# Macaron block: routed expert feed-forwards around light and heavy attention

A Trainium2 kernel in Tile, and a series of changes to it. Each change is traced through the code, then its result is given.

The kernel runs eight batches of 1024 tokens through a top-2 expert feed-forward, an attention block with a light windowed and a heavy routed branch, and a second expert feed-forward. Batch 0 in the first feed-forward and batch 7 in the last use `dense`, which applies all eight experts weighted by the gates; the other batches go through `rows`, `experts` and indirect gathers. The TensorEngine writes PSUM tiles taken from `bank`, `pexp` and `psim`, the vector and scalar engines evacuate them, and the intermediate results `h_a` and `h_b` live in DRAM tiles. Every instruction is first recorded as an `Op`; a draft plan estimates times and chooses an order, and a second plan emits that order under `tc.manual_schedule()`. Semaphores come from the tracked tile accesses, with explicit `waits` for the readers of the heavy scatters.

## The inputs

The reference program's inputs, by name, type and shape:

~~~text
L0_attn_x: float32 [8, 1024, 256]
L0_attn_gamma_h: float32 [256]
L0_attn_wq_h: float32 [256, 512]
L0_attn_wkv_h: float32 [256, 1024]
L0_attn_wo_h: float32 [512, 256]
L0_attn_ln_g: float32 [256]
L0_attn_ln_b: float32 [256]
L0_attn_wqkv_l: float32 [256, 1536]
L0_attn_wo_l: float32 [512, 256]
L0_attn_rt_q: float32 [256]
L0_attn_rt_kv: float32 [256]
L0_ffn_router_w: float32 [256, 8]
L0_ffn_router_b: float32 [8]
L0_ffn_W1: float32 [8, 256, 128]
L0_ffn_b1: float32 [8, 128]
L0_ffn_W2: float32 [8, 128, 256]
L0_ffn_b2: float32 [8, 256]
~~~

## The kernel

This version passes the check below. Parts that the changes do not touch are left out, as marked.

~~~python
import math
from bisect import insort
from contextlib import ExitStack
import concourse.bacc as bacc
import concourse.bass as bass
import concourse.tile as tile
from concourse import mybir
from concourse.bass import ts
from concourse.masks import make_identity
from concourse._compat import with_exitstack
from concourse.tensor_handle import Tile
F32 = mybir.dt.float32
BF16 = mybir.dt.bfloat16
F16 = mybir.dt.float16
I32 = mybir.dt.int32
AF = mybir.ActivationFunctionType
ALU = mybir.AluOpType
AX = mybir.AxisListType
PSUM = bass.MemoryType.PSUM
DRAM = bass.MemoryType.DRAM
SP = mybir.EngineType.SP
SYNC = mybir.DependencyInfo(mybir.DependencyClass.Sync, mybir.DependencyReason.DATA)
TABLES = (AF.Exp, AF.Gelu)
P = 128
B, N, D = 8, 1024, 256
NT = N // P
KD = D // P
E, FE = 8, 128
H, DH, W = 8, 64, 64
INNER = H * DH
KI = INNER // P
NSEL = 256
HALF = 512
EPS = 1e-5
MASKED = -(2.0**100)
FIRST = ((1,), (2, 3), (4, 5), (6, 7))
LAST = ((0, 1), (2, 3), (4, 5), (6,))
EARLY = (7,)
MOST = max(map(len, FIRST + LAST))
def slots(many):
    return (many * 2 * N + E * (P - 1)) // P
WROW = KD * FE + D + 1
PE, DVE, ACT, POOL, DMA = "tensor", "vector", "scalar", "gpsimd", "sync"
ENGINES = (PE, DVE, ACT, POOL, DMA)
LATE, LATE_DMA = 150, 500
SIGNAL = {PE: 45, DVE: 26, ACT: 24, POOL: 24, DMA: 17}
SWITCH = 1295
AHEAD = 40
ROUNDS, MORE = 5, 1.15
RATE = 270.0
TURN = 185
QUARTER = 29
GATE = 3413.0
def span(a):
    if not isinstance(a, bass.AP):
        return (a.name, 0, 1 << 40, 0, 1 << 40)
    t, steps = a.tensor, a.ap
    reach = lambda s: sum((n - 1) * abs(k) for k, n in s) + 1
    if not isinstance(a.offset, int):
# ... lines 60 to 68 left out
def free(a):
    return math.prod(a.shape[1:])
class Op:
    def __init__(self, plan, engines, call, outs, ins, kind, **how):
        self.engines, self.call, self.kind, self.how = engines, call, kind, how
        self.outs, self.ins = outs, ins
        self.k, self.group, self.waits, self.made = len(plan.ops), None, (), None
        self.behind = None
        plan.ops.append(self)
# ... lines 78 to 103 left out
class Engine:
    def __init__(self, plan, name):
        self.plan, self.name = plan, name
    def __getattr__(self, method):
        def record(*args, **kw):
# ... lines 109 to 120 left out
            if "dma" in method:
# ... lines 122 to 126 left out
                if self.name == POOL:
                    how["issue"] = 1890 if kw.get("compute_op") else 1300
                    how["lag"] = 4400 if kw.get("compute_op") else 2700
            elif self.name == PE:
                how.update(self.work(method, outs[0], ins, kw))
            elif self.name == POOL:
                op = kw.get("op")
# ... lines 134 to 142 left out
    def work(method, out, ins, kw):
        rows, cols, n = ins[0].shape[0], free(ins[0]), free(out)
        if method == "transpose":
            return {"work": 109.5, "array": (128, 128)}
        if ins[0].dtype in (BF16, F16):
            return {"work": max(25, n / 2.4 + 5), "array": (128, 128)}
        array = (64 if rows <= 64 else 128, 64 if cols <= 64 else 128)
        if array == (64, 64):
            return {"work": 58 * n / 64, "array": array}
        t = max(n * 2 / 2.4, cols / 1.2) + 4
        return {"work": t if array != (128, 128) else 2 * t, "array": array}
class Plan:
    def __init__(self, tc, draft=None):
        self.tc, self.nc, self.ops = tc, tc.nc, []
        self.tag = {}
        self.draft = draft
        self.banks = 0
        self.loose = []
        for name in ENGINES:
            setattr(self, name, Engine(self, name))
    def pool(self, ctx, name, bufs, **where):
        made = ctx.enter_context(self.tc.tile_pool(name=name, bufs=1, **where))
        shared, count = name not in ("cons", "dram"), {}
        class Pool:
            @staticmethod
            def tile(shape, dtype, tag, name):
                if shared:
                    count[tag] = count.get(tag, -1) + 1
                    tag = f"{tag}.{count[tag] % bufs}"
                t = made.tile(shape, dtype, tag=tag, name=name)
                if shared:
                    self.tag[t.name] = tag
                return t
        return Pool
    def banked(self, ctx, name, bufs, **where):
        made = ctx.enter_context(self.tc.tile_pool(name=name, bufs=1, **where))
        self.banks, ready = bufs, {}
        def make(shape, dtype, tile_name, i):
            return made.tile(shape, dtype, tag=f"{name}.{i}", name=tile_name)
# ... lines 182 to 187 left out
            def tile(shape, dtype, name):
                i = len(self.loose)
                self.loose.append((shape, dtype, name))
                if self.draft:
                    assert self.draft.loose[i] == self.loose[i]
                    return ready[i]
                t = make(shape, dtype, name, 0)
                self.tag[t.name] = i
                return t
        return Pool
    def copy(self, dst, src):
        nc = self.nc
        def call(engine):
            return nc.vector.tensor_copy(dst, src) if engine == DVE else nc.scalar.copy(dst, src)
        return Op(self, (DVE, ACT), call, [dst], [src], "copy")
    def scale(self, dst, by):
        nc = self.nc
        def call(engine):
            return getattr(nc, engine).tensor_tensor(dst, dst, by, op=ALU.mult)
        return Op(self, (DVE, POOL), call, [dst], [dst, by], "mult")
    def count(self, dst, src):
        nc = self.nc
        def call(_):
            with nc.allow_low_precision(reason="whole numbers up to 8"):
                return nc.vector.tensor_reduce(dst, src, axis=AX.X, op=ALU.add)
        return Op(self, (DVE,), call, [dst], [src], "tensor_reduce")
    def numbers(self, index):
        nc, values = self.nc, []
        def call(_):
            made, got = nc.values_load_multi_w_load_instructions(
                index,
                engines=[SP],
                min_val=0,
                max_val=E - 1,
                skip_runtime_bounds_check_because="the experts' numbers are bounded on the chip",
            )
            values.extend(got)
            return made[0]
        o = Op(self, (DMA,), call, [], [index], "numbers")
        return o, values
    def fetch(self, dst, table, numbers, i):
        nc = self.nc
        read, values = numbers
        def call(_):
            return nc.sync.dma_start(
                out=dst,
                in_=table[bass.ds(values[i], 1), :, :].rearrange("e p c -> (e p) c"),
            )
# ... lines 236 to 303 left out
    @staticmethod
    def turned(before):
        after = [[] for _ in before]
        for k, qs in enumerate(before):
            for q in qs:
                after[q].append(k)
        return after
    def in_turn(self, before, result, bank_of):
        place = {k: i for i, (_, k, _) in enumerate(result)}
        before = [set(qs) for qs in before]
        lines = {}
        for i in sorted(range(len(bank_of)), key=lambda i: min(place[k] for k in self.users[i])):
            lines.setdefault(bank_of[i], []).append(i)
        for line in lines.values():
            for i, j in zip(line, line[1:]):
                for k in self.users[j]:
                    before[k].update(self.users[i])
        return before
    def schedule(self, before, after, rank):
        ops = self.ops
        missing = [len(qs) for qs in before]
        ready = [0.0] * len(ops)
        waiting = {e: [] for e in ENGINES}
        for o in ops:
            if not missing[o.k]:
                for e in o.engines:
                    insort(waiting[e], (rank[o.k], o.k))
        now = dict.fromkeys(ENGINES, 0.0)
        table, array, lane, end = None, (128, 128), 0.0, 0.0
# ... lines 333 to 336 left out
        free_at = dict.fromkeys(range(self.banks), 0.0)
        def run(t, work):
            while work > 1e-6:
                while clock[1] + GATE <= t:
                    busy = clock[2] / GATE
                    clock[0] = 1.0 if busy > (0.93 if clock[0] < 1 else 0.52) else 0.5
                    clock[1] += GATE
                    clock[2] = 0.0
                step = min(work / clock[0], clock[1] + GATE - t)
                clock[2] += step
                t += step
                work -= step * clock[0]
            return t
# ... lines 350 to 374 left out
        while len(result) < len(ops):
# ... lines 376 to 378 left out
            for x in o.engines:
                waiting[x].remove((rank[k], k))
            stale = set(o.engines)
            func = o.how.get("func")
# ... lines 383 to 416 left out
            for q in after[k]:
# ... lines 418 to 420 left out
                if not missing[q]:
                    for x in ops[q].engines:
                        insort(waiting[x], (rank[q], q))
                        stale.add(x)
            for x in stale:
# ... lines 426 to 442 left out
        def next_of(e):
            best = None
            for b, k in waiting[e][:AHEAD]:
                t = max(now[e], ready[-k] - takes[-k])
                place = (t if t > now[e] + 60 else now[e], b, k)
                if best is None or place < best[0]:
                    best = (place, t, -k)
            return best and best[1:]
# ... lines 451 to 470 left out
    def order(self):
        before = self.edges()
        after = self.turned(before)
        this = best = self.schedule(before, after, range(len(self.ops)))
        for _ in range(ROUNDS):
            from_end = self.backward(before, *this[1:])
            this = self.schedule(before, after, [-t for t in from_end])
            best = min(best, this, key=lambda x: x[0])
        self.best = best
        self.opened = list(best[3].items())
        return [(k, e) for _, k, e in best[1]]
    def emit(self, order):
        tc = self.tc
        with tc.manual_schedule():
            for k, e in order:
# ... lines 486 to 488 left out
                for q in o.waits:
                    tc.add_manual_dep(o.made, q.made.name, SYNC, reason="what was sent is there")
# ... lines 491 to 494 left out
def macaron(tc: tile.TileContext, *args):
    with tile.TileContext(bacc.Bacc("TRN2", target_bir_lowering=False, num_devices=1)) as scratch:
        draft = Plan(scratch)
        program(draft, *args)
        order = draft.order()
    plan = Plan(tc, draft)
    program(plan, *args, order=order)
# ... lines 502 to 523 left out
):
# ... lines 525 to 534 left out
    h_a = [dram.tile([N, D], F32, tag=f"h_a{b}", name=f"h_a{b}") for b in range(B)]
    h_b = [dram.tile([N, D], F32, tag=f"h_b{b}", name=f"h_b{b}") for b in range(B)]
    wpk = dram.tile([E, P, WROW], F32, tag="wpk", name="wpk")
    def by_tile(src, b):
        return src[b].rearrange("(t p) d -> p t d", p=P)
    def load(src, name):
        t = cons.tile(list(src.shape), F32, tag=name, name=name)
        nc.scalar.dma_start(out=t, in_=src)
        return t
    x1_0 = one.tile([P, NT, D], F32, tag="x1", name="x1_0at")
    first_loads = []
    def in_line(out, in_, **kw):
        o = nc.sync.dma_start(out=out, in_=in_, **kw)
        o.behind = first_loads[-1] if first_loads else None
        first_loads.append(o)
    def load_x1_0(t):
        in_line(x1_0[:, t : t + 2, :], by_tile(x, 0)[:, t : t + 2, :])
    for t in range(0, 4, 2):
        load_x1_0(t)
    gam_sb = load(gamma_h, "gam_sb")
    b1_sb = load(b1, "b1_sb")
    def all_experts(name, dma_start, between=None):
        t = one.tile([P, 2 * E * D], F32, tag="hbuf", name=name)
        w1_of, w2_of = t[:, : E * D], t[:, E * D :]
        w1_of = w1_of.rearrange("p (e k h) -> p k e h", k=KD, e=E)
        w2_of = w2_of.rearrange("p (e d) -> p e d", e=E)
        for e in range(0, E, 4):
            for k in range(KD):
                dma_start(out=w1_of[:, k, e : e + 4, :], in_=w1[:, k, e : e + 4, :])
            dma_start(out=w2_of[:, e : e + 4, :], in_=w2[:, e : e + 4, :])
            if between and not e:
                for t in range(4, NT, 2):
                    between(t)
        return w1_of, w2_of
    experts_0 = all_experts("experts_0", in_line, load_x1_0)
    rw_sb = load(router_w, "rw_sb")
    rb_sb = cons.tile([P, E], F32, tag="rb_sb", name="rb_sb")
    nc.scalar.dma_start(out=rb_sb, in_=router_b.partition_broadcast(P))
    wpk_p = wpk.rearrange("e p c -> p e c")
    for k in range(KD):
        in_line(wpk_p[:, :, ts(k, FE)], w1[:, k, :, :])
    in_line(wpk_p[:, :, KD * FE : KD * FE + D], w2)
    in_line(wpk_p[:, :, WROW - 1], b1, allow_slow_non_contiguous=True)
    ident = cons.tile([P, P], F32, tag="ident", name="ident")
    make_identity(nc, ident)
    mhalf = cons.tile([P, NT], F32, tag="mhalf", name="mhalf")
    nc.gpsimd.memset(mhalf, -0.5)
    econst = cons.tile([P, 1], F32, tag="econst", name="econst")
    nc.gpsimd.memset(econst, math.e)
    lower = cons.tile([P, E, E], BF16, tag="lower", name="lower")
    nc.gpsimd.memset(lower, 1.0)
    nc.gpsimd.affine_select(
        out=lower,
        in_=lower,
# ... lines 589 to 594 left out
    later = cons.tile([P, P], BF16, tag="later", name="later")
    nc.gpsimd.memset(later, 1.0)
    nc.gpsimd.affine_select(
        out=later,
# ... lines 599 to 605 left out
    ones = cons.tile([P, 1], F32, tag="ones", name="ones")
    nc.gpsimd.memset(ones, 1.0)
    ones_b = cons.tile([P, P], BF16, tag="ones_b", name="ones_b")
    nc.gpsimd.memset(ones_b, 1.0)
    first = cons.tile([P, slots(MOST)], F32, tag="first", name="first")
# ... lines 611 to 617 left out
    place_f = two.tile([P, D], F32, tag="o", name="place_f")[:, :P]
    nc.gpsimd.iota(
        place_f,
        pattern=[[1, P]],
        base=0,
        channel_multiplier=0,
        allow_small_or_imprecise_dtypes=True,
    )
    place = cons.tile([P, P], F16, tag="place", name="place")
    nc.vector.tensor_copy(place, place_f)
    by_row = cons.tile([P, NT], F32, tag="by_row", name="by_row")
    by_part = cons.tile([P, MOST * NT], F32, tag="by_part", name="by_part")
    for t, tiles, parts, base in [(by_row, P, 1, 0)] + [
        (by_part[:, ts(i, NT)], 1, NT, i * N) for i in range(MOST)
    ]:
        nc.gpsimd.iota(
            t,
            pattern=[[tiles, NT]],
            base=base,
            channel_multiplier=parts,
            allow_small_or_imprecise_dtypes=True,
        )
    b2_sb = two.tile([P, D], F32, tag="o", name="b2_sb")[:96, :]
    nc.vector.memset(b2_sb, 0.0)
    expert = cons.tile([96, 1], F32, tag="expert", name="expert")
    nc.gpsimd.memset(expert, -1.0)
    for i in range(3):
        nc.sync.dma_start(out=b2_sb[32 * i : 32 * i + E, :], in_=b2).behind = first_loads[4]
        nc.gpsimd.iota(
            expert[32 * i : 32 * i + 32, :],
            pattern=[[0, 1]],
            base=0,
            channel_multiplier=1,
            allow_small_or_imprecise_dtypes=True,
        )
    all_sel = cons.tile([96, E], BF16, tag="all_sel", name="all_sel")
    nc.vector.tensor_scalar(all_sel, place_f[:96, :E], expert, None, op0=ALU.is_equal)
    b2_part = two.tile([P, 2 * D], BF16, tag="hrow", name="b2_part")[:96, :D]
    b2_s = cons.tile([96, D], BF16, tag="b2_s", name="b2_s")
    nc.vector.tensor_copy(b2_s, b2_sb)
    for i in range(1, 3):
        nc.vector.tensor_copy(b2_part, b2_sb)
        nc.vector.tensor_tensor(b2_sb, b2_sb, b2_part, op=ALU.subtract)
        nc.vector.tensor_copy(b2_s[32 * i : 32 * i + 32, :], b2_sb[32 * i : 32 * i + 32, :])
    attention_weights = []
    def load_later(src, name):
        t = cons.tile([P, *src.shape[-2:]] if name == "rt_sb" else list(src.shape), F32, tag=name, name=name)
        attention_weights.append((t, src.partition_broadcast(P) if name == "rt_sb" else src))
        return t
# ... lines 667 to 674 left out
    gam16 = cons.tile([P, KD], F32, tag="gam16", name="gam16")
    nc.vector.tensor_scalar_mul(gam16, gam_sb, D**0.5)
    evict = nc.copy
    def bank(name):
        return pmm.tile([P, HALF], F32, name=name)
    def stats(src, n):
        st = two.tile([P, NT, 6], F32, tag="st", name=f"st_{n}")
        mv = two.tile([P, NT, 2], F32, tag="mv", name=f"mv_{n}")
        ve = two.tile([P, NT], F32, tag="ve", name=f"ve_{n}")
        rstd = two.tile([P, NT], F32, tag="rstd", name=f"rstd_{n}")
# ... lines 685 to 692 left out
        return mv, rstd
    def normalise(dst, src, mv, rstd, t):
        nc.vector.tensor_scalar(
            dst, src, mv[:, t, 0:1], rstd[:, t : t + 1], op0=ALU.subtract, op1=ALU.mult
        )
    v = one.tile([P, NT, INNER], F32, tag="v", name="v")
    kT = one.tile([P, KI, N], F32, tag="kT", name="kT")
    qT = one.tile([P, KI, N], F32, tag="qT", name="qT")
    light_done, written = [0], {}
    last_tiles, ended = [], [0]
    def sized(pool, shape, dtype, tag, name, most):
        t = pool.tile([shape[0], most], dtype, tag=tag, name=name)
        t = t[:, : math.prod(shape[1:])]
        return t if len(shape) == 2 else t.rearrange("p (a b) -> p a b", a=shape[1])
    def split(at, n):
        shape = list(at.shape)
        low = sized(one, shape, F32, "low", f"low_{n}", 2 * MOST * NT)
        high = sized(one, shape, F32, "high", f"high_{n}", 2 * MOST * NT)
        whole = sized(two, shape, I32, "cmp", f"whole_{n}", 512)
        nc.vector.tensor_copy(whole, at)
        nc.vector.tensor_single_scalar(whole, whole, -P, op=ALU.bitwise_and)
        nc.vector.tensor_copy(high, whole)
        nc.vector.tensor_tensor(low, at, high, op=ALU.subtract)
        return high, low
    def who(dst, high, low, tiles, numbers, starts, stops, n):
# ... lines 718 to 724 left out
        nc.vector.tensor_tensor(
            tiled, tiled, numbers.unsqueeze(2).to_broadcast([P, NT, tiles]), op=ALU.mult
        )
        spot = two.tile([P, NT, P], F16, tag="cmp", name=f"spot_{n}")
# ... lines 729 to 732 left out
        for t in range(NT):
            nc.tensor.matmul(
                dst,
                spot[:, t, :],
                tiled[:, t, :],
# ... lines 738 to 740 left out
    def rows(f, src, group, routed):
        many, g = len(group), f"{group[0]}f{f}"
        NS, T = slots(many), many * NT
        ys = passing.tile([MOST * N, D], F32, tag=f"y{f}", name=f"y_{g}")[: many * N, :]
        def small(shape, name, dtype=F32, pool=one):
            most = math.prod(shape[1:]) * MOST // many if T in shape else shape[1]
            return sized(pool, shape, dtype, name, f"{name}_{g}", most)
        lg = small([P, T, E], "lg")
        rank = small([P, T, E], "erank")
        for i_b, b in enumerate(group):
            n = f"{b}f{f}"
            y = one.tile([P, NT, D], F32, tag="rows", name=f"rows_{n}")
            asked = nc.sync.dma_start(out=y, in_=by_tile(src, b))
            asked.waits = completed[b] if f else ()
            asked.behind = first_loads[9] if group == FIRST[0] and not f else None
            mv, rstd = yield from stats(y, n)
            ls = lg[:, ts(i_b, NT), :]
            for hf in range(2):
                yT = one.tile([P, KD, HALF], F32, tag="yTf", name=f"yTf_{n}_{hf}")
                for h in range(2):
                    pt = bank(f"pt_{n}_{hf}_{h}")
                    for i in range(2):
                        t = 4 * hf + 2 * h + i
                        normalise(y[:, t, :], y[:, t, :], mv, rstd, t)
                        for k in range(KD):
                            nc.tensor.transpose(pt[:, ts(2 * k + i, P)], y[:, t, ts(k, P)], ident)
                    evict(yT[:, :, ts(h, 2 * P)], pt.rearrange("p (k c) -> p k c", k=KD))
                nc.sync.dma_start(
                    out=ys[ts(i_b, N), :].rearrange("(p t) d -> p t d", t=NT)[:, ts(hf, 4), :],
                    in_=y[:, ts(hf, 4), :],
                )
                logits(ls[:, ts(hf, 4), :], yT, 4, f"{n}_{hf}")
                yield
            better(ls, rank[:, ts(i_b, NT), :], NT, n)
            yield
        chosen = sized(two, [P, T, E], BF16, "cmp", f"chosen_{g}", 1024)
        nc.vector.tensor_scalar(chosen, rank, 2.0, None, op0=ALU.is_lt)
        pc = bank(f"pc_{g}")
        flat = chosen.rearrange("p t e -> p (t e)")
        nc.tensor.matmul(pc[:, : E * T], later, flat, start=True, stop=True)
        nc.tensor.matmul(pc[:, E * T : 2 * E * T], ones_b, flat, start=True, stop=True)
        cnt = sized(two, [P, E, T], F32, "cmp", f"cnt_{g}", 512)
        nc.vector.tensor_copy(cnt, pc[:, E * T : 2 * E * T].rearrange("p (t e) -> p e t", e=E))
        upto = small([P, E, T], "upto")
        nc.vector.tensor_tensor_scan(
            upto.rearrange("p e t -> p (e t)"),
            ones.to_broadcast([P, E * T]),
            cnt.rearrange("p e t -> p (e t)"),
            0.0,
            op0=ALU.mult,
            op1=ALU.add,
        )
        tot = small([P, E], "tot")
        nc.vector.tensor_reduce(tot, cnt, axis=AX.X, op=ALU.add)
        pad_i = small([P, E], "pad_i", I32)
        nc.vector.tensor_scalar_add(pad_i, tot, float(P - 1))
        nc.vector.tensor_single_scalar(pad_i, pad_i, -P, op=ALU.bitwise_and)
        pad = small([P, E], "pad")
        nc.vector.tensor_copy(pad, pad_i)
        end = small([P, E], "end")
# ... lines 801 to 819 left out
        for c in range(2):
            both = two.tile([P, 2, T, E], F32, tag="cmp", name=f"mine_{g}_{c}")
# ... lines 822 to 854 left out
        cmp = two.tile([P, NS, E], F32, tag="cmp", name=f"ends_{g}")
# ... lines 856 to 872 left out
    def experts(f, group, routed, results):
        many, n = len(group), f"{group[0]}f{f}"
        NS = slots(many)
        _, _, te_i, sel, rows_of, token = routed[group[0]]
        ys = passing.tile([slots(MOST) * P, D], F32, tag=f"ys{f}", name=f"ys_{n}")[: NS * P, :]
        for q in range(0, NS, 4):
# ... lines 879 to 881 left out
            ph = pexp.tile([P, 4, P], F32, tag="ph", name=f"ph_{n}_{q}")
            for j in range(0, here, 2):
                m = f"{n}_{q}_{j}"
                two_of = min(2, here - j)
                xp = three.tile([P, 2, D], F32, tag="xp", name=f"xp_{m}")
                for i in range(two_of):
# ... lines 888 to 896 left out
                    w = wpool.tile([P, WROW], F32, tag="wt", name=f"wt_{m}_{i}")
# ... lines 898 to 903 left out
                xT = two.tile([P, 2, KD, P], F32, tag="xTe", name=f"xTe_{m}")
# ... lines 905 to 916 left out
            act = two.tile([P, 4, P], F32, tag="act", name=f"act_{n}_{q}")
            for i in range(here):
                nc.scalar.activation(act[:, i, :], ph[:, i, :], AF.Gelu, bias=wt[i][:, WROW - 1 : WROW])
            for j in range(0, here, 2):
# ... lines 921 to 924 left out
                for i in range(two_of):
# ... lines 926 to 933 left out
                    nc.tensor.matmul(
                        po[:, ts(i, D)],
                        act[:, j + i, :],
                        wt[j + i][:, KD * FE : KD * FE + D],
                        start=False,
                        stop=True,
                    )
                yp = two.tile([P, 2, D], F32, tag="yp", name=f"yp_{m}")
                evict(yp[:, :two_of].rearrange("p i d -> p (i d)"), po[:, : two_of * D])
                nc.sync.dma_start(
                    out=ys[r0 : r0 + two_of * P, :].rearrange("(i p) d -> p i d", p=P),
                    in_=yp[:, :two_of, :],
# ... lines 946 to 949 left out
    def better(ls, rank, tiles, n):
        mine = ls.unsqueeze(3).to_broadcast([P, tiles, E, E])
        other = ls.unsqueeze(2).to_broadcast([P, tiles, E, E])
        gt = two.tile([P, tiles, E, E], F32, tag="cmp", name=f"gt_{n}")
        eq = two.tile([P, tiles, E, E], F32, tag="cmp", name=f"eq_{n}")
        nc.vector.tensor_tensor(gt, other, mine, op=ALU.is_gt)
        nc.vector.tensor_tensor(eq, other, mine, op=ALU.is_equal)
        nc.vector.tensor_tensor(
            eq, eq, lower.unsqueeze(1).to_broadcast([P, tiles, E, E]), op=ALU.mult
        )
        nc.vector.tensor_tensor(gt, gt, eq, op=ALU.add)
        nc.vector.tensor_reduce(rank, gt, axis=AX.X, op=ALU.add)
    def logits(dst, yT, tiles, n):
        pl = bank(f"pl_{n}")
        for i in range(tiles):
            for k in range(KD):
                nc.tensor.matmul(
                    pl[:, ts(i, E)],
                    yT[:, k, ts(i, P)],
                    rw_sb[:, k, :],
                    start=(k == 0),
                    stop=(k == KD - 1),
                )
        nc.vector.tensor_tensor(
            dst,
            pl[:, : tiles * E].rearrange("p (t e) -> p t e", e=E),
            rb_sb.unsqueeze(1).to_broadcast([P, tiles, E]),
            op=ALU.add,
        )
    def softmax(best, name_of):
        e = name_of("gexp")
        nc.vector.tensor_tensor(e, best[1], best[0], op=ALU.subtract)
        ex = name_of("gex")
        nc.gpsimd.tensor_tensor(ex, econst.to_broadcast([P, e.shape[1]]), e, op=ALU.pow)
        gate = name_of("gate0"), name_of("gate1")
        nc.vector.tensor_scalar(e, ex, 1.0, 2.0, op0=ALU.add, op1=ALU.mult)
        nc.vector.reciprocal(gate[0], e)
        nc.vector.tensor_tensor(gate[1], gate[0], ex, op=ALU.mult)
        return gate
    def dense(rows_of, weights, n, yT=None):
        m = len(rows_of)
        w1_of, w2_of = weights
        st = two.tile([P, NT, 6], F32, tag="st", name=f"st_{n}")
        mv = two.tile([P, NT, 2], F32, tag="mv", name=f"mv_{n}")
        ve = two.tile([P, NT], F32, tag="ve", name=f"ve_{n}")
        rstd = two.tile([P, NT], F32, tag="rstd", name=f"rstd_{n}")
# ... lines 996 to 998 left out
        nc.vector.tensor_scalar_add(ve[:, :m], mv[:, :m, 1], EPS)
        nc.gpsimd.tensor_tensor(rstd[:, :m], ve[:, :m], mhalf[:, :m], op=ALU.pow)
        if yT is None:
            yT = one.tile([P, KD, HALF], F32, tag="yTf", name=f"yTf_{n}")
        for h in range(m // 2):
            pt = bank(f"pt_{n}_{h}")
            for i in range(2):
                y = two.tile([P, D], F32, tag="y", name=f"y_{n}_{h}_{i}")
                normalise(y, rows_of[2 * h + i], mv, rstd, 2 * h + i)
                for k in range(KD):
                    nc.tensor.transpose(pt[:, ts(2 * k + i, P)], y[:, ts(k, P)], ident)
            evict(yT[:, :, ts(h, 2 * P)], pt.rearrange("p (k c) -> p k c", k=KD))
        yield
        lg = sized(two, [P, m, E], F32, "cmp2", f"lg_{n}", NT * slots(MOST) // 2)
        logits(lg, yT, m, n)
        rank = sized(two, [P, m, E], F32, "cmp2", f"erank_{n}", NT * slots(MOST) // 2)
        better(lg, rank, m, n)
        mine, best = [], []
        both = two.tile([P, 3, m, E], F32, tag="cmp", name=f"mine_{n}")
        for c in range(2):
            nc.vector.tensor_scalar(both[:, c], rank, float(c), None, op0=ALU.is_equal)
            nc.vector.tensor_tensor(both[:, 2], both[:, c], lg, op=ALU.mult)
            l = sized(one, [P, m], F32, f"best{c}", f"best{c}_{n}", MOST * NT)
            nc.vector.tensor_reduce(l, both[:, 2], axis=AX.X, op=ALU.add)
            best.append(l)
        gate = softmax(best, lambda tag: sized(one, [P, m], F32, tag, f"{tag}_{n}", MOST * NT))
        weight = sized(two, [P, m, E], F32, "weight", f"weight_{n}", 4 * E)
        for c in range(2):
            nc.vector.tensor_tensor(
                both[:, c], both[:, c], gate[c].unsqueeze(2).to_broadcast([P, m, E]), op=ALU.mult
            )
        nc.vector.tensor_tensor(weight, both[:, 0], both[:, 1], op=ALU.add)
        yield
        for e in range(E):
            ph = pexp.tile([P, 4, P], F32, tag="ph", name=f"ph_{n}_{e}")
            flat = ph.rearrange("p i c -> p (i c)")[:, : m * P]
            for k in range(KD):
                nc.tensor.matmul(
                    flat,
                    w1_of[:, k, e, :],
                    yT[:, k, : m * P],
                    start=(k == 0),
                    stop=(k == KD - 1),
                )
            act = two.tile([P, 4, P], F32, tag="act", name=f"act_{n}_{e}")
            nc.scalar.activation(
                act.rearrange("p i c -> p (i c)")[:, : m * P], flat, AF.Gelu, bias=b1_sb[:, e : e + 1]
            )
            for j in range(0, m, 2):
                po = bank(f"po_{n}_{e}_{j}")
                for i in range(2):
                    nc.tensor.matmul(
                        po[:, ts(i, D)],
                        all_sel[:, e : e + 1].to_broadcast([96, P]),
                        b2_s,
                        start=True,
                        stop=False,
                    )
                    nc.tensor.matmul(
                        po[:, ts(i, D)],
                        act[:, j + i, :],
                        w2_of[:, e, :],
                        start=False,
                        stop=True,
                    )
                for i in range(2):
                    nc.vector.scalar_tensor_tensor(
                        rows_of[j + i],
                        po[:, ts(i, D)],
                        weight[:, j + i, e : e + 1],
                        rows_of[j + i],
# ... lines 1070 to 1073 left out
    def combine(dst, routed, results, t, n):
        (at, gate), (ys, size) = routed[:2], results
        for c in range(2):
            col = slice(t, t + 1)
            got = three.tile([P, D], F32, tag="got", name=f"got{c}_{n}_{t}")
            nc.gpsimd.indirect_dma_start(
                got,
                None,
                ys,
                bass.IndirectOffsetOnAxis(ap=at[:, c, col], axis=0),
                bounds_check=size - 1,
            )
            nc.vector.scalar_tensor_tensor(
                dst, got, gate[c][:, col], dst, op0=ALU.mult, op1=ALU.add
            )
    def last(b, routed, results):
        for t in range(NT):
            o = two.tile([P, D], F32, tag="o", name=f"o_{b}_{t}")
            nc.sync.dma_start(out=o, in_=by_tile(h_b, b)[:, t, :]).waits = completed[b]
            combine(o, routed[b], results[b], t, f"{b}o")
            nc.sync.dma_start(out=by_tile(out, b)[:, t, :], in_=o)
            yield
    def soften(sim, keys, n):
        nmax = three.tile([P, 4], F32, tag="nmax", name=f"nmax_{n}")
# ... lines 1098 to 1105 left out
        a = pool.tile([P, 4, keys], F32, tag=tag, name=f"a_{n}")
        asum = three.tile([P, 4], F32, tag="asum", name=f"asum_{n}")
# ... lines 1108 to 1120 left out
    def keys_first(a, starts, n):
        pa = bank(f"pa_{n}")
        for i in range(4):
            k = slice(starts[i % 2], starts[i % 2] + P)
            nc.tensor.transpose(pa[:, ts(i, P)], a[:, i, k], ident)
        at = three.tile([P, 4, P], F32, tag="at", name=f"at_{n}")
        evict(at.rearrange("p i q -> p (i q)"), pa)
        return at
    def attend_heavy(qT, q0, kT, v, n, loT):
        for g in range(2):
            sim = psim.tile([P, 2, HALF], F32, tag="sim", name=f"sim_{n}_{g}")
# ... lines 1132 to 1158 left out
    OWN, OTHER = (0, W), (P, 0)
    def windows_beside(t):
        return [w for w in range(2) if (w == 0 and t > 0) or (w == 1 and t + 1 < NT)]
    def scores_light(t, g, n):
        q0 = t * P
        sim = psim.tile([P, 2, HALF], F32, tag="sim", name=f"sim_{n}_{g}")
        sim = sim[:, :, : 6 * W].rearrange("p j (c k) -> p j c k", c=2)
        def score(c, w, j, at, k0, keys):
            some, r = slice(w * W, (w + 1) * W), slice(j * DH, (j + 1) * DH)
            nc.tensor.matmul(
                sim[some, j, c, at : at + keys],
                qT[r, 2 * g + c, q0 + w * W : q0 + (w + 1) * W],
                kT[r, 2 * g + c, k0 : k0 + keys],
                start=True,
                stop=True,
            ).how["work"] = QUARTER * keys / W
# ... lines 1175 to 1193 left out
    def values_light(a, vside, t, g, loT, n):
# ... lines 1195 to 1199 left out
        bt = two.tile([P, 2, P], F32, tag="bt", name=f"bt_{n}_{g}")
# ... lines 1201 to 1231 left out
    def pc_of(pr, i):
        return pr[:, ts(i, 4 * NT)]
    def front(b, routed, results, xTs, chosen):
        n = f"{b}at"
        x1 = x1_0
        if b:
            x1 = one.tile([P, NT, D], F32, tag="x1", name=f"x1_{n}")
# ... lines 1239 to 1249 left out
        rstd2 = two.tile([P, NT], F32, tag="rstd2", name=f"rstd2_{n}")
# ... lines 1251 to 1255 left out
        xT = one.tile([P, KD, N], F32, tag="xT", name=f"xT_{n}")
        for hf in range(2):
            for h in (2 * hf, 2 * hf + 1):
                pt = bank(f"pt_{n}_{h}")
                for i in range(2):
                    t = 2 * h + i
                    y = two.tile([P, D], F32, tag="y", name=f"y_{n}_{t}")
# ... lines 1263 to 1276 left out
        sc = two.tile([P, 2, NT], F32, tag="sc", name=f"sc_{n}")
        for t in range(NT):
            for r in range(2):
                junk = two.tile([P, D], F32, tag="y", name=f"junk_{n}_{t}_{r}")
# ... lines 1281 to 1291 left out
        work = one.tile([P, 3, 32], F32, tag="work", name=f"work_{n}")
# ... lines 1293 to 1316 left out
        for i in range(8):
            if i == 4:
                nc.vector.tensor_tensor(left, left, behind, op=ALU.add)
            over = two.tile([P, 1024], BF16, tag="cmp", name=f"over_{n}_{i}")[:, : 30 * NT]
# ... lines 1321 to 1327 left out
            many = one.tile([P, 30], BF16, tag="many", name=f"many_{n}_{i}")
# ... lines 1329 to 1349 left out
        taken = one.tile([P, 2, 2, NT], BF16, tag="taken", name=f"taken_{n}")
# ... lines 1351 to 1390 left out
        token = two.tile([P, 2, 2], I32, tag="best", name=f"best_i_{n}")
# ... lines 1392 to 1397 left out
    def heavy(b, chosen, spread):
        n = f"{b}at"
        token = chosen[b]
        hbuf = one.tile([P, 4096], F32, tag="hbuf", name=f"hbuf_{n}")
# ... lines 1402 to 1418 left out
        mv = one.tile([P, 4, 2], F32, tag="hmv", name=f"hmv_{n}")
        st = one.tile([P, 4, 6], F32, tag="hst", name=f"hst_{n}")
# ... lines 1421 to 1423 left out
        rn = two.tile([P, 4], F32, tag="rn", name=f"rn_{n}")
# ... lines 1425 to 1479 left out
        for qt in range(2):
# ... lines 1481 to 1495 left out
            else:
                hrow = two.tile([P, D], F32, tag="hrow", name=f"hrow_{n}_{qt}")
# ... lines 1498 to 1501 left out
        if b in EARLY:
            add_heavy(b, h_a[b])
    def project(b, xTs, hf):
        n = f"{b}at"
        xT = xTs[b]
# ... lines 1507 to 1546 left out
    def light(b):
# ... lines 1548 to 1550 left out
        if b == B - 1:
            t = one.tile([P, NT, D], F32, tag="x1", name="x1_last")
# ... lines 1553 to 1555 left out
        def prepare(t):
            ha = three.tile([P, D], F32, tag="ha", name=f"ha_{n}_{t}")
            nc.sync.dma_start(out=ha, in_=by_tile(h_a, b)[:, t, :]).waits = completed.get(b, ())
            vside = two.tile([P, KI, DH], F32, tag="vside", name=f"vside_{n}_{t}")
            for w, src in enumerate((t - 1, t + 1)):
# ... lines 1561 to 1568 left out
        def finish(t, loT):
# ... lines 1570 to 1579 left out
            if last_rows_of:
                nc.vector.tensor_tensor(last_rows_of[t], po[:, :D], ha, op=ALU.add)
                ended[0] = t + 1
                return
            nc.vector.tensor_tensor(ha, po[:, :D], ha, op=ALU.add)
            nc.sync.dma_start(out=by_tile(h_b, b)[:, t, :], in_=ha)
        prepare(0)
        waiting = None
        for t in range(NT):
            loT = two.tile([P, KI, P], F32, tag="loT", name=f"loT_{n}_l{t}")
# ... lines 1590 to 1603 left out
        finish(NT - 1, waiting[4])
        if b not in EARLY:
            add_heavy(b, h_b[b])
        yield
    def add_heavy(b, h):
        n = f"{b}at"
        sent = []
        for qt in range(2):
            o = nc.gpsimd.indirect_dma_start(
                h,
                bass.IndirectOffsetOnAxis(ap=chosen[b][:, 0, qt : qt + 1], axis=0),
                spread[b][qt],
                None,
                bounds_check=N - 1,
                compute_op=ALU.add,
            )
            o.group = f"sent_{n}"
            sent.append(o)
        completed[b] = sent
    def first_dense():
        tiles = [x1_0[:, t, :] for t in range(NT)]
        for hf in range(2):
            yT = qT[:, :KD, ts(hf, HALF)]
            yield from dense(tiles[4 * hf : 4 * hf + 4], experts_0, f"0f0_{hf}", yT)
    def last_dense(c, last_weights):
        if not last_weights:
            last_weights.extend(all_experts("experts_1", nc.sync.dma_start))
        assert ended[0] >= 2 * c + 2
        yield from dense(last_tiles[2 * c : 2 * c + 2], last_weights, f"7f1_{c}")
        for t in (2 * c, 2 * c + 1):
            nc.sync.dma_start(out=by_tile(out, B - 1)[:, t, :], in_=last_tiles[t])
        yield
    routed, results = ({}, {}), ({}, {})
    xTs, chosen, spread, completed = {}, {}, {}, {}
    def first_rows(group):
        return rows(0, x, group, routed[0])
    def first_experts(group):
        yield from experts(0, group, routed[0], results[0])
    def front_of(b):
        if b < B:
            yield from front(b, routed[0], results[0], xTs, chosen)
    def heavy_of(b):
        if b < B:
            yield from heavy(b, chosen, spread)
    def project_of(b, hf):
        if b < B:
            yield from project(b, xTs, hf)
    def last_rows(group):
        return rows(1, h_b, group, routed[1])
    def last_experts(group):
        yield from experts(1, group, routed[1], results[1])
    def last_sum(b):
        if b >= 0:
            yield from last(b, routed[1], results[1])
    def attention_loads():
        for t, src in attention_weights:
            in_line(t, src)
        yield
    def steps(group):
        return 5 * len(group) + 4, -(-slots(len(group)) // 4)
# ... lines 1664 to 1703 left out
def kernel(**inputs):
# ... lines 1705 to 1707 left out
    def rows(a):
        a = np.asarray(a)
        return a.reshape(-1, P, a.shape[-1]).transpose(1, 0, 2)
    def column(a):
        return np.asarray(a).reshape(-1, P).T
# ... lines 1713 to 1734 left out
    for name, a in given.items():
        a = np.ascontiguousarray(a)
        arrays[f"in_{name}"] = a
        args.append(
            nc.dram_tensor(f"in_{name}", a.shape, mybir.dt.from_np(a.dtype), kind="ExternalInput").ap()
        )
    args.append(nc.dram_tensor("out_x", (B, N, D), F32, kind="ExternalOutput").ap())
# ... lines 1742 to 1746 left out
~~~

## The check

Each version is built for the chip and then run in the instruction-level simulator with its race detector on. The run must end, and the outputs must be finite and agree with the reference within bounds. A version can fail by a data race (a PSUM bank conflict among them), a semaphore race, a deadlock, NaN or inf, wrong values, a read of memory that it has not written, or a refusal by the build. The simulator fills memory that was never written with NaN and refuses most reads of bytes that still belong to an earlier tile. Tile gives a tile its slot at its first write; tiles of one tag take their slots in the order in which the code first writes them, while other ready work may be reordered; a deadlock over slots is found when the kernel is built.

## Change 1, to the kernel above

~~~diff
--- before.py
+++ after.py
@@ -1607,15 +1607,24 @@
         yield
     def add_heavy(b, h):
         n = f"{b}at"
-        sent = []
+        old, sent = three.tile([P, 2, D], F32, tag="xp", name=f"part_{n}"), []
+        for qt in range(2):
+            nc.gpsimd.indirect_dma_start(
+                old[:, qt, :],
+                None,
+                h,
+                bass.IndirectOffsetOnAxis(ap=chosen[b][:, 0, qt : qt + 1], axis=0),
+                bounds_check=N - 1,
+            )
+        for qt in range(2):
+            nc.vector.tensor_tensor(old[:, qt, :], old[:, qt, :], spread[b][qt], op=ALU.add)
         for qt in range(2):
             o = nc.gpsimd.indirect_dma_start(
                 h,
                 bass.IndirectOffsetOnAxis(ap=chosen[b][:, 0, qt : qt + 1], axis=0),
-                spread[b][qt],
+                old[:, qt, :],
                 None,
                 bounds_check=N - 1,
-                compute_op=ALU.add,
             )
             o.group = f"sent_{n}"
             sent.append(o)
~~~

`add_heavy` now gathers the selected rows of `h` into a tile of tag `xp`, adds `spread[b][qt]` on the vector engine, and scatters the sums back with plain writes instead of accumulating ones. Two things are to be checked: whether the gathers into `old` read rows of `h` whose earlier writes have all landed, and whether the indices in `chosen[b]` name each row once across both `qt`.

In `light`, `finish` records the stores `nc.sync.dma_start(out=by_tile(h_b, b)[:, t, :], in_=ha)`, and `add_heavy(b, h_b[b])` comes after `finish(NT - 1, waiting[4])`. Each gather names the whole DRAM tile `h` as its source, so it overlaps all these stores and waits for their completion through the access history; `combine` gathers from `ys` likewise without `waits`. Batch 7 passes `h_a[7]` from `heavy`, where the same overlap orders the gathers after any earlier store, and is skipped in `light`, so no `h` gets two scatter pairs. The gathers are recorded before the scatters, and each scatter reads `old` after its vector add. The gathers see landed rows.

Two columns of 128 indices make 256, which is `NSEL`. By the Trainium skill's "DMA: Bandwidth & Descriptors", an index repeated within one DMA keeps one writer's data, and in accumulating form one addend; an accumulating DMA beside another that no wait separates can lose a write too. The kernel's accumulating scatters, a pair in one group, therefore already rest on 256 different rows, and `chosen[b]` is untouched. With different rows each sum is written once, whichever scatter of the group lands first. `completed[b]` still holds both scatters, and `old` has the `xp` shape, so no slot grows.

Verdict: it passes the check.

Result: the version passed the check.

## Change 2, to the kernel above

~~~diff
--- before.py
+++ after.py
@@ -34,7 +34,7 @@
 EPS = 1e-5
 MASKED = -(2.0**100)
 FIRST = ((1,), (2, 3), (4, 5), (6, 7))
-LAST = ((0, 1), (2, 3), (4, 5), (6,))
+LAST = ((0, 1), (2, 3), (4,), (5,), (6,))
 EARLY = (7,)
 MOST = max(map(len, FIRST + LAST))
 def slots(many):
@@ -147,6 +147,8 @@
         if ins[0].dtype in (BF16, F16):
             return {"work": max(25, n / 2.4 + 5), "array": (128, 128)}
         array = (64 if rows <= 64 else 128, 64 if cols <= 64 else 128)
+        if cols <= 32:
+            return {"work": n / 2.4, "array": (128, 32)}
         if array == (64, 64):
             return {"work": 58 * n / 64, "array": array}
         t = max(n * 2 / 2.4, cols / 1.2) + 4
@@ -567,7 +569,9 @@
                     between(t)
         return w1_of, w2_of
     experts_0 = all_experts("experts_0", in_line, load_x1_0)
-    rw_sb = load(router_w, "rw_sb")
+    rw_sb = cons.tile([P, KD, 4 * E], F32, tag="rw_sb", name="rw_sb")
+    nc.vector.memset(rw_sb, 0.0)
+    nc.scalar.dma_start(out=rw_sb[:, :, :E], in_=router_w)
     rb_sb = cons.tile([P, E], F32, tag="rb_sb", name="rb_sb")
     nc.scalar.dma_start(out=rb_sb, in_=router_b.partition_broadcast(P))
     wpk_p = wpk.rearrange("e p c -> p e c")
@@ -746,7 +750,7 @@
             most = math.prod(shape[1:]) * MOST // many if T in shape else shape[1]
             return sized(pool, shape, dtype, name, f"{name}_{g}", most)
         lg = small([P, T, E], "lg")
-        rank = small([P, T, E], "erank")
+        rank = small([P, T, E], "erank", BF16)
         for i_b, b in enumerate(group):
             n = f"{b}f{f}"
             y = one.tile([P, NT, D], F32, tag="rows", name=f"rows_{n}")
@@ -769,7 +773,7 @@
                     out=ys[ts(i_b, N), :].rearrange("(p t) d -> p t d", t=NT)[:, ts(hf, 4), :],
                     in_=y[:, ts(hf, 4), :],
                 )
-                logits(ls[:, ts(hf, 4), :], yT, 4, f"{n}_{hf}")
+                logits(ls[:, ts(hf, 4), :], yT, yT[:, 0, :], 4, f"{n}_{hf}")
                 yield
             better(ls, rank[:, ts(i_b, NT), :], NT, n)
             yield
@@ -958,21 +962,25 @@
             eq, eq, lower.unsqueeze(1).to_broadcast([P, tiles, E, E]), op=ALU.mult
         )
         nc.vector.tensor_tensor(gt, gt, eq, op=ALU.add)
-        nc.vector.tensor_reduce(rank, gt, axis=AX.X, op=ALU.add)
-    def logits(dst, yT, tiles, n):
+        nc.count(rank, gt)
+    def logits(dst, yT, spare, tiles, n):
         pl = bank(f"pl_{n}")
-        for i in range(tiles):
-            for k in range(KD):
+        for k in range(KD):
+            for i in range(tiles):
                 nc.tensor.matmul(
-                    pl[:, ts(i, E)],
+                    pl[4 * E * i : 4 * E * (i + 1), :P],
+                    rw_sb[:, k, :],
                     yT[:, k, ts(i, P)],
-                    rw_sb[:, k, :],
                     start=(k == 0),
                     stop=(k == KD - 1),
                 )
+        some = 4 * E * tiles
+        turned = spare[:some, :P]
+        evict(turned, pl[:some, :P])
+        nc.tensor.transpose(pl[:, P : P + some], turned, ident[:some, :some])
         nc.vector.tensor_tensor(
             dst,
-            pl[:, : tiles * E].rearrange("p (t e) -> p t e", e=E),
+            pl[:, P : P + some].rearrange("p (t e) -> p t e", e=4 * E)[:, :, :E],
             rb_sb.unsqueeze(1).to_broadcast([P, tiles, E]),
             op=ALU.add,
         )
@@ -1010,8 +1018,8 @@
             evict(yT[:, :, ts(h, 2 * P)], pt.rearrange("p (k c) -> p k c", k=KD))
         yield
         lg = sized(two, [P, m, E], F32, "cmp2", f"lg_{n}", NT * slots(MOST) // 2)
-        logits(lg, yT, m, n)
-        rank = sized(two, [P, m, E], F32, "cmp2", f"erank_{n}", NT * slots(MOST) // 2)
+        logits(lg, yT, two.tile([P, D], F32, tag="y", name=f"turned_{n}"), m, n)
+        rank = sized(two, [P, m, E], BF16, "cmp2", f"erank_{n}", NT * slots(MOST))
         better(lg, rank, m, n)
         mine, best = [], []
         both = two.tile([P, 3, m, E], F32, tag="cmp", name=f"mine_{n}")
~~~

The change makes the padded `rw_sb` the stationary operand in `logits`, transposes the result back through `spare`, stores `rank` in bfloat16, and splits one group of `LAST`. Two things are to be checked: whether the interleaved accumulation groups in `pl` keep their partial sums on separate 32-partition strips, and whether the `spare` region has no reader left when `turned` is written over it.

Each matmul in `logits` has 32 stationary columns and writes `pl[4 * E * i : 4 * E * (i + 1), :P]`, partitions 32i to 32i+31. The Trainium skill's "PSUM — Partial Sum Buffer" limits what a starting matmul clears to the bank times the quadrants it writes. With `k` outermost up to four groups are open together, but each sits in its own quadrant, so every `k = 1` matmul adds to its own `k = 0` sum. The memset zeroes the padding columns, so all 32 rows of a strip are written and finite.

In `rows`, `turned` covers `yT[:, 0, :128]`, read only by the matmul with `k = 0, i = 0`. `evict` reads `pl`, so it follows all eight matmuls, and nothing after `logits` reads that `yT`. `dense` needs `yT` for `w1_of` and passes a fresh `y` tile. The transpose puts tokens on partitions in columns 128 onward, and `[:, :, :E]` keeps the eight real experts. Ranks 0 to 7 are exact in bfloat16. With the split group `MOST` stays 2, and `rows`, `experts` and `steps` take the group's length. Per partition `rw_sb` grows by 192 bytes while `erank` shrinks by 256.

Verdict: it passes the check.

Result: the version passed the check.

## Change 3, on top of change 2

~~~diff
--- before.py
+++ after.py
@@ -974,13 +974,9 @@
                     start=(k == 0),
                     stop=(k == KD - 1),
                 )
-        some = 4 * E * tiles
-        turned = spare[:some, :P]
-        evict(turned, pl[:some, :P])
-        nc.tensor.transpose(pl[:, P : P + some], turned, ident[:some, :some])
         nc.vector.tensor_tensor(
             dst,
-            pl[:, P : P + some].rearrange("p (t e) -> p t e", e=4 * E)[:, :, :E],
+            pl[:, : tiles * E].rearrange("p (t e) -> p t e", e=E),
             rb_sb.unsqueeze(1).to_broadcast([P, tiles, E]),
             op=ALU.add,
         )
~~~

The change removes the copy of `pl` into `turned` and the transpose back, and adds `rb_sb` to the first `tiles * E` columns of `pl` directly. Two things are to be checked: whether those columns of `pl` hold tokens on partitions and experts along the free dimension as `dst` expects, and whether all 128 partitions read there have been written for every value of `tiles`.

The matmuls in `logits` have `rw_sb[:, k, :]` as stationary operand and `yT[:, k, ts(i, P)]` as moving operand. Their output therefore has the 32 padded experts of tile `i` on partitions 32i to 32i+31 and 128 tokens along the free dimension. The add reads `pl[:, : tiles * E]` as "p (t e)", with a token on each partition. The layout is wrong, so a caller with four tiles gets logits mixed up between tokens and experts, though finite ones.

`rows` and `first_dense` pass four tiles, so 4 × 32 = 128 partitions are written and the read is allowed. `last_dense` passes `last_tiles[2 * c : 2 * c + 2]`, so `m` and `tiles` are 2. The matmuls write partitions 0 to 63, yet the add reads 16 columns on all 128. Partitions 64 to 127 of that `bank` tile were never written under the name `pl` and still belong to the bank's previous tile.

The misplaced logits would show only when outputs are compared. The refused read in the first `last_dense` call stops execution before that.

Verdict: it reads memory that it has not written, or goes out of bounds.

Result: the version read memory that it had not written, or went out of bounds.

~~~text
RuntimeError: Attempt to read data for psum tensor pl_7f1_0_1452 (id: 1377) accessed memory that's potentially conflicting with
  - pb_7atl7_0_1450 (line 183, id: 1375)
~~~
